# A change to a kernel

A Trainium2 kernel in raw Bass. Each change is traced through the code before it is run; then its result is given, and at the end why.

## The inputs

From the reference program:

~~~python
kernel_name = 'mk_gps_d1_gnn_r16_01db31'
~~~

The reference program's inputs, by name, type and shape:

~~~text
x: float32 [3125, 256]
src: int32 [53125]
dst: int32 [53125]
edge_weight: float32 [53125]
L0_gnn_W: float32 [256, 256]
L0_gnn_b: float32 [256]
L0_mix_Wq: float32 [256, 256]
L0_mix_Wk: float32 [256, 256]
L0_mix_Wv: float32 [256, 256]
L0_mix_Wm: float32 [256, 256]
L0_mix_W1: float32 [512, 512]
L0_mix_W2: float32 [512, 256]
L0_mix_g1: float32 [256]
L0_mix_b1: float32 [256]
L0_mix_g2: float32 [256]
L0_mix_b2: float32 [256]
L0_ffn_gate_w: float32 [256, 16]
L0_ffn_gate_b: float32 [16]
L0_ffn_w1: float32 [16, 256, 512]
L0_ffn_w2: float32 [16, 256, 512]
L0_ffn_w3: float32 [16, 512, 256]
~~~

## The kernel

This version passes the check below. Parts that the changes do not touch are left out, as marked.

~~~python
from contextlib import ExitStack
import concourse.bass as bass
from concourse import mybir
ALU = mybir.AluOpType
ACT = mybir.ActivationFunctionType
F32 = mybir.dt.float32
BF16 = mybir.dt.bfloat16
I32 = mybir.dt.int32
AX = mybir.AxisListType.X
DVE = (mybir.EngineType.DVE,)
PE = (mybir.EngineType.PE,)
SP = (mybir.EngineType.SP,)
P = 128
U = 5
LN_EPS = 1e-5
ATT_EPS = 1e-6
HEADS = 8
def gps_layer(nc, x, src, dst, edge_weight, gnn_W, gnn_b, Wq, Wk, Wv, Wm, W1, W2, g1, b1, g2, b2,
              gate_w, gate_b, ew1, ew2, ew3, out):
    N, C = x.shape
    KC = C // P
    NT = -(-N // P)
    LAST = N - (NT - 1) * P
    TURNS = NT // U
    E = src.shape[0]
    GE = 25
    EP = N // GE
    NG = E // (EP * GE)
    GT = -(-(EP * GE) // P)
    BINS = NT
    STEPS = GT + BINS - 1
    SU = 7
    PIECES = 7
    HID = W1.shape[1]
    HC = HID // P
    NE = gate_w.shape[1]
    EH = ew1.shape[2]
    EHC = EH // P
    ETILES = (2 * N + NE * (P - 1)) // P
    HD = C // HEADS
    HPC = P // HD
    DT = 3
    assert NT == U * TURNS and EP * GE * NG == E and STEPS % SU == 0 and ETILES % 2 == 0
    assert NG % 2 == 1 and (NT - 1) % DT == 0
    xn_rows = nc.dram_tensor("xn_rows", [N, C], F32).ap()
    slot_rows = nc.dram_tensor("slot_rows", [ETILES * P, C], F32).ap()
    expert_rows = nc.dram_tensor("expert_rows", [ETILES * P, C], F32).ap()
    with ExitStack() as ctx:
        def sb(name, shape, dt=F32):
            return ctx.enter_context(nc.sbuf_tensor(name, shape, dt))
        def sem(name):
            return ctx.enter_context(nc.semaphore(name))
        xn = sb("xn", [P, NT, C])
        xnT = sb("xnT", [P, KC, NT * P])
        agg = sb("agg", [P, NT, C])
        arena = sb("arena", [P, 2 * NT * C])
        rows = [arena[:, h * NT * C:h * NT * C + GT * C].rearrange("p (t c) -> p t c", c=C) for h in range(2)]
        ident = sb("ident", [P, P])
        iota_bins = sb("iota_bins", [P, NT * P], mybir.dt.int16)
        iota = sb("iota", [P, P])
        before = sb("before", [P, P])
# ... lines 62 to 76 left out
        KV = sb("KV", [P, KC, P + 1])
# ... lines 78 to 91 left out
        count = sb("count", [EP, 1 + BINS * GE])
# ... lines 93 to 95 left out
        ordered = sb("ordered", [P, PIECES, GT])
        place_i = sb("place_i", [EP, 3, GE], I32)
        place_f = sb("place_f", [EP, 2, GE])
        ends_i = sb("ends_i", [1, BINS], I32)
        meets = edge_i[0:1, :, :].rearrange("p a b -> p (a b)")[:, 0:STEPS * BINS].bitcast(F32).rearrange("p (a b) -> p a b", b=BINS)
        pair_f = sb("pair_f", [1, STEPS, 2])
        pairs = [sb(f"pairs{h}", [1, STEPS, 2], I32) for h in range(2)]
        gather_i = [sb(f"gather_i{h}", [P, GT], I32) for h in range(2)]
        node = [sb(f"node{h}", [P, GT]) for h in range(2)]
        weight = [sb(f"weight{h}", [P, GT]) for h in range(2)]
        hot = sb("hot", [P, SU, P])
        iota_i = sb("iota_i", [P, 64], I32)
        at = [NT * C]
        def ring(width, slots_=U, start=None):
            if start is not None:
                at[0] = start
            a = arena[:, at[0]:at[0] + slots_ * width].rearrange("p (s c) -> p s c", c=width)
            at[0] += slots_ * width
            return a
        tok = ring(C)
        feat = ring(C)
        neg = ring(C)
        wide = ring(2 * C)
        assert at[0] <= 2 * NT * C
        e_w1 = ring(KC * EH, 2, 0)
        e_w2 = ring(KC * EH, 2)
        e_w3 = ring(EHC * C, 2)
        e_x = ring(C, 2)
        e_xT = ring(C, 2)
        e_act = ring(EH, 2)
        e_hid = ring(EH, 2)
        e_y = ring(C, 2)
        assert at[0] <= 2 * NT * C
        x_again = ring(C, U, 0)
        nbr = ring(C)
        c_y1 = ring(C, DT, 0)
        c_y2 = ring(C, DT)
        c_out = ring(C, DT)
        s_x = ring(C, DT)
        squares = arena[:, 0:NT * C].rearrange("p (t c) -> p t c", c=C)
        r_at = [0]
        def routing(*shape, dt=F32):
            n = 1
            for s in shape:
                n *= s
            a = arena[:, r_at[0]:r_at[0] + n]
            r_at[0] += n
            if len(shape) == 2:
                a = a.rearrange("p (a b) -> p a b", b=shape[1])
            return a if dt == F32 else a.bitcast(dt)
        bank = [ctx.enter_context(nc.psum_tensor(f"bank{i}", [P, 512], F32)) for i in range(8)]
        x_loaded, edges_loaded, weights_loaded, zero_pad = sem("x_loaded"), sem("edges_loaded"), sem("weights_loaded"), sem("zero_pad")
        consts_ready, var_ready, std_ready, xn_ready, xn_stored = sem("consts_ready"), sem("var_ready"), sem("std_ready"), sem("xn_ready"), sem("xn_stored")
        gnn_turned, gnnT_ready = sem("gnn_turned"), sem("gnnT_ready")
        ring_tok, ring_turned, ring_feat, ring_kept = sem("ring_tok"), sem("ring_turned"), sem("ring_feat"), sem("ring_kept")
        ring_kv, ring_kv_sb, ring_kneg, ring_kexp, ring_k = sem("ring_kv"), sem("ring_kv_sb"), sem("ring_kneg"), sem("ring_kexp"), sem("ring_k")
        kv_part, kv_added, kvd_ready = sem("kv_part"), sem("kv_added"), sem("kvd_ready")
        counts_ready, prefix_ready, record_ready, ordered_ready, list_ready = sem("counts_ready"), sem("prefix_ready"), sem("record_ready"), sem("ordered_ready"), sem("list_ready")
        hot_ready, met, group_added = sem("hot_ready"), sem("met"), sem("group_added")
        gathered = [sem("gathered0"), sem("gathered1")]
        ordered_read = sem("ordered_read")
        x_back, x_base = sem("x_back"), sem("x_base")
        ring_q, ring_q_sb, ring_qneg, ring_qexp, ring_qelu = sem("ring_q"), sem("ring_q_sb"), sem("ring_qneg"), sem("ring_qexp"), sem("ring_qelu")
        ring_att, ring_msg, ring_msgT, ring_msgT_sb = sem("ring_att"), sem("ring_msg"), sem("ring_msgT"), sem("ring_msgT_sb")
        ring_mm, ring_mm_sb, ring_n1, ring_n1T, ring_n1T_sb = sem("ring_mm"), sem("ring_mm_sb"), sem("ring_n1"), sem("ring_n1T"), sem("ring_n1T_sb")
        ring_h, ring_h_sb, ring_h2, ring_h2_sb, ring_n2 = sem("ring_h"), sem("ring_h_sb"), sem("ring_h2"), sem("ring_h2_sb"), sem("ring_n2")
        ring_nbr, ring_nbrT, ring_nbrT_sb, ring_gnn, ring_x1, ring_x1_kept = sem("ring_nbr"), sem("ring_nbrT"), sem("ring_nbrT_sb"), sem("ring_gnn"), sem("ring_x1"), sem("ring_x1_kept")
        ring_n3, ring_n3_kept, ring_n3T, ring_n3T_sb, ring_gate, ring_logit = sem("ring_n3"), sem("ring_n3_kept"), sem("ring_n3T"), sem("ring_n3T_sb"), sem("ring_gate"), sem("ring_logit")
        mean_ready = [sem(f"mean{n}_ready") for n in range(3)]
        dev_ready = [sem(f"deviation{n}_ready") for n in range(3)]
        logits_neg, exp_ready, choice_counts, choice_prefix, slots_ready = sem("logits_neg"), sem("exp_ready"), sem("choice_counts"), sem("choice_prefix"), sem("slots_ready")
        slots_zeroed = sem("slots_zeroed")
# ... lines 168 to 174 left out
        def ready(t):
            return t + 1 + U
        def free(t):
            return t + 1
        def tile_of(a, i, j):
            return a[:].rearrange("p (a b) c -> p a b c", b=U)[:, bass.ds(i, 1), j, :].rearrange("p a c -> p (a c)")
        def xnT_of(k, i, j):
            return xnT[:, k, :].rearrange("p (a b c) -> p a b c", b=U, c=P)[:, bass.ds(i, 1), j, :].rearrange("p a c -> p (a c)")
        def edges_of(a, g):
            return a.rearrange("p (g c) -> p g c", c=GE)[:, bass.ds(g, 1), :].rearrange("p g c -> p (g c)")
        x_tiles = x[0:(NT - 1) * P, :].rearrange("(t p) c -> p t c", p=P)
        block = ctx.enter_context(nc.Block())
        @block.sync
        def _(sp):
            sp.dma_start(xn[:, 0:NT - 1, :], x_tiles).then_inc(x_loaded, 16)
            sp.wait_ge(zero_pad, 1)
            sp.dma_start(xn[0:LAST, NT - 1, :], x[(NT - 1) * P:N, :]).then_inc(x_loaded, 16)
            for a, b in ((src_i, src), (dst_i, dst), (wgt[:, :], edge_weight)):
                sp.dma_start(a, b.rearrange("(p c) -> p c", p=EP)).then_inc(edges_loaded, 16)
            chunks = "(k p) n -> p k n"
            loads = [(wkv[:, :, 0:C], Wk.rearrange(chunks, p=P)), (wkv[:, :, C:2 * C], Wv.rearrange(chunks, p=P)),
# ... lines 196 to 202 left out
            for a, b in loads:
                sp.dma_start(a, b).then_inc(weights_loaded, 16)
            with nc.allow_non_contiguous_dma(reason="two short columns"):
                for k in range(KC):
                    sp.dma_start(g1c[:, k:k + 1], g1[k * P:(k + 1) * P].rearrange("(p a) -> p a", a=1)).then_inc(weights_loaded, 16)
                    sp.dma_start(b1c[:, k:k + 1], b1[k * P:(k + 1) * P].rearrange("(p a) -> p a", a=1)).then_inc(weights_loaded, 16)
            sp.wait_ge(consts_ready, 1)
            sp.dma_start(slot_rows.rearrange("(p t) c -> p t c", p=P),
                         agg[:, 0, :].unsqueeze(1).to_broadcast([P, ETILES, C])).then_inc(slots_zeroed, 16)
            sp.wait_ge(xn_ready, 1)
            sp.dma_start(xn_rows[0:(NT - 1) * P, :].rearrange("(t p) c -> p t c", p=P), xn[:, 0:NT - 1, :]).then_inc(xn_stored, 16)
            sp.dma_start(xn_rows[(NT - 1) * P:N, :], xn[0:LAST, NT - 1, :]).then_inc(xn_stored, 16)
            sp.wait_ge(group_added, NG + 2)
            for i in range(TURNS):
                if i >= 1:
                    sp.wait_ge(ring_x1, ready(i * U - 1))
                sp.dma_start(x_again[:, 0:U - 1, :], x_tiles[:, i * U:i * U + U - 1, :]).then_inc(x_back, 16)
                if i < TURNS - 1:
                    sp.dma_start(x_again[:, U - 1, :], x_tiles[:, i * U + U - 1, :]).then_inc(x_back, 16)
                else:
                    sp.dma_start(x_again[0:LAST, U - 1, :], x[(NT - 1) * P:N, :]).then_inc(x_back, 16)
            sp.wait_ge(slots_ready, 1)
            for n in range(DT):
                sp.wait_ge(scattered[n], 32 * (NT - 1) // DT + (32 if n == 0 else 0))
            with sp.Fori(0, ETILES // 2) as i:
                for h in range(2):
                    e = nc.values_load(owner[0:1, :].rearrange("p (a b) -> p a b", b=2)[:, bass.ds(i, 1), h], engines=SP,
                                       min_val=0, max_val=NE - 1,
                                       skip_runtime_bounds_check_because="it is a minimum with NE - 1 of a count")
                    sp.wait_ge(e_hidden, 2 * i + h + 1)
                    sp.wait_ge(e_out, 2 * i + h + 1)
                    sp.nop(nofuse=True)
                    sp.dma_start(e_x[:, h, :], slot_rows.rearrange("(a b p) c -> a b p c", b=2, p=P)[bass.ds(i, 1), h, :, :]
# ... lines 236 to 240 left out
            for n in range(DT):
                sp.wait_ge(y_stored[n], 16 + 16 * (NT - 1) // DT + (16 if n == 0 else 0))
        @block.scalar
        def _(act):
# ... lines 245 to 257 left out
            with act.Fori(0, TURNS) as i:
                for j in range(U):
                    t = i * U + j
                    act.wait_ge(ring_turned, free(t))
                    act.nop(nofuse=True)
                    act.activation(tok[:, j, :], tile_of(xn, i, j), ACT.Copy).then_inc(ring_tok, 1)
                for j in range(U):
                    t = i * U + j
# ... lines 266 to 274 left out
            def deviations(n, i):
                act.wait_ge(mean_ready[n], i + 1)
                act.nop(nofuse=True)
                for j in range(U):
                    act.activation(neg[:, j, :], tok[:, j, :], ACT.Square, bias=tiny[:, 4, j:j + 1],
                                   accum_out=tiny[:, 5, j:j + 1])
                act.drain()
                act.activation(tiny[:, 6, 0:U], tiny[:, 5, 0:U], ACT.Sqrt, scale=1.0 / C, bias=epsc[:, 0:1]).then_inc(dev_ready[n], 1)
            act.wait_ge(weights_loaded, 16 * 16)
            act.wait_ge(group_added, NG + 2)
            with act.Fori(0, TURNS) as i:
                for j in range(U):
                    act.wait_ge(ring_q, ready(i * U + j))
# ... lines 288 to 317 left out
                for j in range(U):
                    act.activation(nbr[:, j, :], tile_of(agg, i, j), ACT.Copy).then_inc(ring_nbr, 1)
                deviations(1, i)
                for j in range(U):
# ... lines 322 to 324 left out
                for j in range(U):
                    act.wait_ge(ring_x1, ready(i * U + j))
                    act.nop(nofuse=True)
                    act.activation(tile_of(xn, i, j), tok[:, j, :], ACT.Copy, accum_out=tiny[:, 3, j:j + 1]).then_inc(ring_x1_kept, 1)
                deviations(2, i)
                for j in range(U):
# ... lines 331 to 356 left out
            act.wait_ge(y_summed, NT)
            act.dma_start(out[(NT - 1) * P:N, :], c_out[0:LAST, 0, :]).then_inc(y_stored[0], 16)
        @block.gpsimd
        def _(pool):
            for s in (ring_kept, ring_n3_kept):
                pool.sem_inc(s, U)
            for h in range(2):
                pool.sem_inc(e_stored[h], 16)
            pool.memset(xn[:, NT - 1, :], 0.0)
            pool.drain().then_inc(zero_pad, 1)
            pool.memset(epsc[:, :], LN_EPS)
            pool.memset(ones[:, :], 1.0)
            pool.memset(ident[:, :], 0.0)
            pool.memset(before[:, :], 1.0)
            pool.memset(valid[:, :], 1.0)
            pool.memset(KV[:, :, :], 0.0)
            pool.memset(KVd[:, :, :], 0.0)
            pool.memset(agg[:, :, :], 0.0)
            pool.memset(count[:, 0:1], 0.0)
            pool.drain()
            pool.affine_select(out=ident[:, :], in_=ident[:, :], compare_op=ALU.not_equal, fill=1.0, base=0,
                               pattern=[[-1, P]], channel_multiplier=1)
            pool.affine_select(out=before[:, :], in_=before[:, :], compare_op=ALU.is_gt, fill=0.0, base=0,
# ... lines 380 to 384 left out
            pool.drain().then_inc(consts_ready, 1)
            with pool.Fori(0, TURNS) as i:
                for j in range(U):
                    pool.wait_ge(ring_feat, ready(i * U + j))
                    pool.nop(nofuse=True)
                    for k in range(KC):
                        last = pool.tensor_copy(xnT_of(k, i, j), feat[:, j, k * P:(k + 1) * P])
                    last.then_inc(ring_kept, 1)
            def gather(g, h, wait_rows):
                pool.wait_ge(list_ready, g + 1)
                if wait_rows:
                    pool.wait_ge(group_added, g + 1)
                pool.nop(nofuse=True)
                for t in range(GT):
                    pool.indirect_dma_start(rows[h][:, t, :], None, xn_rows,
                                            bass.IndirectOffsetOnAxis(ap=gather_i[h][:, t:t + 1], axis=0)).then_inc(gathered[h], 16)
            pool.wait_ge(xn_stored, 32)
            pool.drain()
            pool.wait_ge(kvd_ready, 1)
            with pool.Fori(0, (NG - 1) // 2) as i:
                for h in range(2):
                    gather(2 * i + h, h, True)
            gather(NG - 1, 0, True)
            pool.wait_ge(weights_loaded, 16 * 16)
            pool.tensor_tensor(bias_row[:, 0, :], bias_row[:, 0, :], bias_row[:, 1, :], ALU.add)
            pool.drain()
            with pool.Fori(0, TURNS) as i:
                pool.wait_ge(x_back, 32 * i + 32)
                pool.nop(nofuse=True)
                for j in range(U):
                    pool.tensor_tensor(x_again[:, j, :], x_again[:, j, :], bias_row[:, 0, :], ALU.add)
                pool.drain()
                for j in range(U):
                    pool.tensor_tensor(x_again[:, j, :], x_again[:, j, :], tile_of(xn, i, j), ALU.add).then_inc(x_base, 1)
                for j in range(U):
                    pool.wait_ge(ring_n3, ready(i * U + j))
                    pool.wait_ge(ring_nbr, ready(i * U + j))
                    pool.nop(nofuse=True)
                    pool.tensor_copy(tile_of(agg, i, j), tok[:, j, :]).then_inc(ring_n3_kept, 1)
            pool.wait_ge(slots_ready, 1)
            pool.wait_ge(slots_zeroed, 16)
            def scatter(n, rows_n):
                for c in range(2):
                    pool.indirect_dma_start(slot_rows, bass.IndirectOffsetOnAxis(ap=s_at[0:rows_n, n, c:c + 1], axis=0),
                                            s_x[0:rows_n, n, :], None).then_inc(scattered[n], 16)
# ... lines 430 to 436 left out
            def collect(n, rows_n):
                for c, y in ((0, c_y1), (1, c_y2)):
                    pool.indirect_dma_start(y[0:rows_n, n, :], None, expert_rows,
                                            bass.IndirectOffsetOnAxis(ap=s_at[0:rows_n, n, c:c + 1], axis=0)).then_inc(y_gathered[n], 16)
            for h in range(2):
                pool.wait_ge(e_stored[h], 16 * (ETILES // 2 + 1))
# ... lines 443 to 450 left out
        def _(pe):
# ... lines 452 to 457 left out
            def turn(j, a):
                for k in range(KC):
                    last = pe.transpose(bank[j][:, k * P:(k + 1) * P], a[:, j, k * P:(k + 1) * P], ident[:, :])
                return last
            def project(j, w, n):
                for k in range(KC):
                    last = pe.matmul(bank[j][:, 0:n], feat[:, j, k * P:(k + 1) * P], w[:, k, 0:n],
                                     start=(k == 0), stop=(k == KC - 1))
                return last
# ... lines 467 to 472 left out
            with pe.Fori(0, TURNS) as i:
# ... lines 474 to 483 left out
                for j in range(U):
                    pe.wait_ge(ring_k, ready(i * U + j))
                    pe.nop(nofuse=True)
                    for m in range(KC):
                        k_m = wide[:, j, m * P:(m + 1) * P]
                        pe.matmul(bank[5 + m][:, 0:P], k_m, wide[:, j, C + m * P:C + (m + 1) * P],
                                  start=(j == 0), stop=(j == U - 1), skip_group_check=True)
                        mask = valid[:, :].rearrange("p (a b) -> p a b", b=U)[:, bass.ds(i, 1), j]
                        last = pe.matmul(bank[5 + m][:, P:P + 1], k_m, mask,
                                         start=False, stop=(j == U - 1), skip_group_check=True)
                last.then_inc(kv_part, 1)
            def order(g):
                pe.wait_ge(counts_ready, g + 1)
                pe.nop(nofuse=True)
                pe.matmul(bank[7][:, 0:BINS], before[0:EP, :], tiny[0:EP, 0, 0:BINS], start=True, stop=True)
                pe.matmul(bank[7][:, 32:32 + BINS], ones[0:EP, :], tiny[0:EP, 0, 0:BINS], start=True, stop=True)\
                    .then_inc(prefix_ready, 1)
                pe.wait_ge(record_ready, g + 1)
                pe.nop(nofuse=True)
                for c in range(GE):
                    last = pe.matmul(bank[7][:, 64:64 + PIECES * GT], in_slot[:, c, :], record[:, c, :, :].rearrange("p a b -> p (a b)"),
                                     start=(c == 0), stop=(c == GE - 1))
                last.then_inc(ordered_ready, 1)
            def add_up(g, g_half, h):
                pe.wait_ge(list_ready, g + 1)
                pe.wait_ge(gathered[h], 16 * GT * (g_half + 1))
                pe.nop(nofuse=True)
                with pe.Fori(0, STEPS // SU) as s:
                    _, pair = nc.values_load_multi_w_load_instructions(
                        pairs[h][0:1, :, :].rearrange("p (a b) c -> p a (b c)", b=SU)[:, bass.ds(s, 1), :].rearrange("p a c -> p (a c)"),
                        engines=PE, min_val=0, max_val=BINS - 1,
                        skip_runtime_bounds_check_because="bins and tiles are clipped when the list is made")
                    for k in range(SU):
                        pe.wait_ge(hot_ready, g * STEPS + s * SU + k + 1)
                        pe.nop(nofuse=True)
                        pe.matmul(bank[k][:, 0:C], hot[:, k, :], rows[h][:, bass.ds(pair[2 * k], 1), :].rearrange("p a c -> p (a c)"),
                                  start=True, stop=True).then_inc(met, 1)
            order(0)
            with pe.Fori(0, (NG - 1) // 2) as i:
                for h in range(2):
                    order(2 * i + h + 1)
                    add_up(2 * i + h, i, h)
            add_up(NG - 1, (NG - 1) // 2, 0)
            pe.wait_ge(group_added, NG + 2)
            with pe.Fori(0, TURNS) as i:
                for j in range(U):
                    pe.wait_ge(ring_logit, free(i * U + j))
# ... lines 531 to 620 left out
        def _(dve):
            for s in (ring_feat, ring_kneg, ring_k, ring_qneg, ring_qelu, ring_msg, ring_n1, ring_n2, ring_x1, ring_n3, ring_logit):
                dve.sem_inc(s, U)
            dve.sem_inc(kv_added, 1)
            dve.sem_inc(group_added, 2)
            for s in (e_feat, e_hidden):
                dve.sem_inc(s, 2)
            dve.wait_ge(x_loaded, 32)
            dve.tensor_reduce(tiny[:, 0, 0:NT], xn[:, :, :], AX, ALU.add)
            dve.drain()
            dve.tensor_scalar(tiny[:, 3, 0:NT], tiny[:, 0, 0:NT], -1.0 / C, None, ALU.mult)
            dve.drain()
            dve.tensor_tensor(xn[:, :, :], xn[:, :, :], tiny[:, 3, 0:NT].unsqueeze(2).to_broadcast([P, NT, C]), ALU.add)
            dve.drain()
            dve.tensor_tensor(squares, xn[:, :, :], xn[:, :, :], ALU.mult)
# ... lines 636 to 658 left out
            with dve.Fori(0, TURNS) as i:
# ... lines 660 to 666 left out
                for j in range(U):
                    dve.wait_ge(ring_kv_sb, ready(i * U + j))
                    dve.nop(nofuse=True)
                    dve.tensor_scalar(neg[:, j, :], wide[:, j, 0:C], 0.0, None, ALU.min).then_inc(ring_kneg, 1)
                for j in range(U):
                    dve.wait_ge(ring_kexp, ready(i * U + j))
# ... lines 673 to 682 left out
            for a in range(HPC):
                own = slice(a * HD, (a + 1) * HD)
                dve.tensor_copy(KVd[own, :, a * HD:(a + 1) * HD], KV[own, :, a * HD:(a + 1) * HD])
                dve.tensor_copy(KVd[own, :, P + a:P + a + 1], KV[own, :, P:P + 1])
            dve.drain().then_inc(kvd_ready, 1)
            iota_b = iota[:, 0:BINS]
            def order(g, h):
                dve.tensor_tensor(in_bin[:, :, :], edges_of(bin_f[:, :], g).unsqueeze(1).to_broadcast([EP, BINS, GE]),
                                  iota_b[0:EP, :].unsqueeze(2).to_broadcast([EP, BINS, GE]), ALU.is_equal)
                dve.drain()
                flat = in_bin[:, :, :].rearrange("p b c -> p (b c)")
                dve.tensor_tensor_scan(count[:, 1:1 + BINS * GE], flat, flat, 0.0, ALU.add, ALU.max)
                dve.drain()
                begin = count[:, 0:BINS * GE].rearrange("p (b c) -> p b c", c=GE)[:, :, 0]
                end = count[:, 1:1 + BINS * GE].rearrange("p (b c) -> p b c", c=GE)[:, :, GE - 1]
                dve.tensor_tensor(tiny[0:EP, 0, 0:BINS], end, begin, ALU.subtract).then_inc(counts_ready, 1)
                dve.wait_ge(prefix_ready, g + 1)
                dve.nop(nofuse=True)
                dve.tensor_copy(tiny[:, 1, 0:BINS], bank[7][:, 32:32 + BINS])
                dve.drain()
                dve.tensor_tensor_scan(tiny[:, 2, 0:BINS], tiny[:, 1, 0:BINS], tiny[:, 1, 0:BINS], 0.0, ALU.add, ALU.max)
                dve.drain()
                dve.tensor_tensor(tiny[:, 3, 0:BINS], tiny[:, 2, 0:BINS], tiny[:, 1, 0:BINS], ALU.subtract)
                dve.drain()
                dve.tensor_tensor(tiny[:, 3, 0:BINS], bank[7][:, 0:BINS], tiny[:, 3, 0:BINS], ALU.add)
                dve.drain()
                dve.scalar_tensor_tensor(tiny[0:EP, 3, 0:BINS], tiny[0:EP, 3, 0:BINS], 1.0, begin, ALU.subtract, ALU.subtract)
# ... lines 710 to 739 left out
                dve.tensor_tensor(meets[:, :, :], tiny[0:1, 4, 0:BINS].unsqueeze(1).to_broadcast([1, STEPS, BINS]),
                                  iota[0:1, 0:STEPS].unsqueeze(2).to_broadcast([1, STEPS, BINS]), ALU.is_lt)
                dve.drain()
                dve.tensor_reduce(pair_f[:, :, 1], meets[:, :, :], AX, ALU.add)
                dve.drain()
                dve.tensor_tensor(pair_f[:, :, 0], iota[0:1, 0:STEPS], pair_f[:, :, 1], ALU.subtract)
                dve.drain()
                dve.tensor_scalar(pair_f[:, :, 0], pair_f[:, :, 0], float(GT - 1), None, ALU.min)
                dve.tensor_scalar(pair_f[:, :, 1], pair_f[:, :, 1], float(BINS - 1), None, ALU.min)
                dve.drain()
                dve.tensor_copy(pairs[h][:, :, :], pair_f[:, :, :])
                dve.wait_ge(ordered_ready, g + 1)
                dve.nop(nofuse=True)
                dve.tensor_copy(ordered[:, :, :], bank[7][:, 64:64 + PIECES * GT].rearrange("p (a b) -> p a b", b=GT))
                dve.drain()
                dve.scalar_tensor_tensor(node[h][:, :], ordered[:, 0, :], float(P), ordered[:, 1, :], ALU.mult, ALU.add)
                dve.scalar_tensor_tensor(gather_i[h][:, :], ordered[:, 2, :], float(P), ordered[:, 3, :], ALU.mult, ALU.add)
                dve.tensor_tensor(weight[h][:, :], ordered[:, 6, :], ordered[:, 5, :], ALU.add)
                dve.drain()
                dve.tensor_tensor(weight[h][:, :], weight[h][:, :], ordered[:, 4, :], ALU.add)
                dve.drain().then_inc(list_ready, 1)
            AHEAD = 4
            def add_up(g, h):
                with dve.Fori(0, STEPS // SU) as s:
                    _, pair = nc.values_load_multi_w_load_instructions(
                        pairs[h][0:1, :, :].rearrange("p (a b) c -> p a (b c)", b=SU)[:, bass.ds(s, 1), :].rearrange("p a c -> p (a c)"),
                        engines=DVE, min_val=0, max_val=BINS - 1,
                        skip_runtime_bounds_check_because="bins and tiles are clipped when the list is made")
                    def make_hot(k):
                        dve.tensor_scalar(hot[:, k, :], iota_bins[:, :].rearrange("p (b c) -> p b c", c=P)[:, bass.ds(pair[2 * k + 1], 1), :]
                                          .rearrange("p a c -> p (a c)"),
                                          node[h][:, bass.ds(pair[2 * k], 1)], weight[h][:, bass.ds(pair[2 * k], 1)],
                                          ALU.is_equal, ALU.mult).then_inc(hot_ready, 1)
                    for k in range(SU + AHEAD):
                        if k < SU:
                            make_hot(k)
                        if k >= AHEAD:
                            k -= AHEAD
                            dve.drain()
                            dve.wait_ge(met, g * STEPS + s * SU + k + 1)
                            dve.nop(nofuse=True)
                            own = agg[:, bass.ds(pair[2 * k + 1], 1), :].rearrange("p a c -> p (a c)")
                            dve.tensor_tensor(own, bank[k][:, 0:C], own, ALU.add)
                dve.drain().then_inc(group_added, 1)
            dve.wait_ge(slots_zeroed, 16)
            order(0, 0)
            with dve.Fori(0, (NG - 1) // 2) as i:
                for h in range(2):
                    order(2 * i + h + 1, 1 - h)
                    add_up(2 * i + h, h)
            add_up(NG - 1, 0)
            def means(n, i, wait):
                dve.wait_ge(wait, ready(i * U + U - 1))
                dve.nop(nofuse=True)
                dve.tensor_scalar(tiny[:, 4, 0:U], tiny[:, 3, 0:U], -1.0 / C, None, ALU.mult).then_inc(mean_ready[n], 1)
            def normalise(n, i, done):
                dve.wait_ge(dev_ready[n], i + 1)
                dve.nop(nofuse=True)
                dve.reciprocal(tiny[:, 7, 0:U], tiny[:, 6, 0:U])
                dve.drain()
                for j in range(U):
                    dve.tensor_scalar(tok[:, j, :], tok[:, j, :], tiny[:, 4, j:j + 1], tiny[:, 7, j:j + 1], ALU.add, ALU.mult)\
                        .then_inc(done, 1)
            with dve.Fori(0, TURNS) as i:
                for j in range(U):
                    dve.wait_ge(ring_q_sb, ready(i * U + j))
                    dve.nop(nofuse=True)
                    dve.tensor_scalar(neg[:, j, :], wide[:, j, 0:C], 0.0, None, ALU.min).then_inc(ring_qneg, 1)
                for j in range(U):
                    dve.wait_ge(ring_qexp, ready(i * U + j))
# ... lines 810 to 835 left out
                for j in range(U):
                    dve.wait_ge(x_base, i * U + j + 1)
                    dve.nop(nofuse=True)
                    dve.tensor_tensor(tok[:, j, :], tok[:, j, :], x_again[:, j, :], ALU.add)
# ... lines 840 to 846 left out
                for j in range(U):
                    dve.wait_ge(ring_gate, ready(i * U + j))
                    dve.nop(nofuse=True)
                    dve.tensor_tensor(tile_of(logits, i, j), bank[j][:, 0:NE], gate_row[:, :], ALU.add).then_inc(ring_logit, 1)
            dve.drain()
            top = routing(NT)
# ... lines 853 to 856 left out
            def wide_of(a):
                return a.unsqueeze(2).to_broadcast([P, NT, NE])
# ... lines 859 to 900 left out
            end = run[:, 1:1 + NE * NT].rearrange("p (e t) -> p e t", t=NT)[:, :, NT - 1]
            dve.tensor_tensor(tiny[:, 0, 0:NE], end, begin, ALU.subtract).then_inc(choice_counts, 1)
            dve.wait_ge(choice_prefix, 1)
            tiles_i = routing(NE, dt=I32)
# ... lines 905 to 939 left out
            def slot_of(i, n):
                return slots[:, :, 0:NT - 1].rearrange("p c (a b) -> p c a b", b=DT)[:, :, bass.ds(i, 1), n].rearrange("p c a -> p (c a)")
            def dense_of(a, i, n):
                return a[:, 0:NT - 1, :].rearrange("p (a b) c -> p a b c", b=DT)[:, bass.ds(i, 1), n, :].rearrange("p a c -> p (a c)")
# ... lines 944 to 971 left out
            def combine(n, rows_n, x1, g_1, g_2):
                dve.scalar_tensor_tensor(c_out[0:rows_n, n, :], c_y1[0:rows_n, n, :], g_1, x1, ALU.mult, ALU.add)
                dve.drain()
                dve.scalar_tensor_tensor(c_out[0:rows_n, n, :], c_y2[0:rows_n, n, :], g_2, c_out[0:rows_n, n, :], ALU.mult, ALU.add)\
                    .then_inc(y_summed, 1)
            def gate_of(c, i, n):
                return gates[:, c, 0:NT - 1].rearrange("p (a b) -> p a b", b=DT)[:, bass.ds(i, 1), n]
# ... lines 979 to 994 left out
_INS = ['x', 'src', 'dst', 'edge_weight', 'L0_gnn_W', 'L0_gnn_b', 'L0_mix_Wq', 'L0_mix_Wk', 'L0_mix_Wv', 'L0_mix_Wm',
        'L0_mix_W1', 'L0_mix_W2', 'L0_mix_g1', 'L0_mix_b1', 'L0_mix_g2', 'L0_mix_b2', 'L0_ffn_gate_w', 'L0_ffn_gate_b',
        'L0_ffn_w1', 'L0_ffn_w2', 'L0_ffn_w3']
_OUTS = [((3125, 256), 'float32')]
def kernel(**inputs):
# ... lines 1000 to 1005 left out
    for name in _INS:
        a = _np.ascontiguousarray(inputs[name])
        arrays[f"in_{name}_dram"] = a
        args.append(nc.dram_tensor(f"in_{name}_dram", a.shape, _mybir.dt.from_np(a.dtype), kind="ExternalInput").ap())
    for i, (shape, dtype) in enumerate(_OUTS):
        dt = _mybir.dt.from_np(_np.dtype(dtype))
        args.append(nc.dram_tensor(f"out_{i}_dram", shape, dt, kind="ExternalOutput").ap())
# ... lines 1013 to 1016 left out
~~~

## The check

Each version is built for the chip and then run in the instruction-level simulator with its race detector on. The run must end, and the outputs must be finite and agree with the reference within bounds. A version can fail by a data race, a semaphore race, a deadlock, NaN or inf, wrong values, a read of memory that it has not written, or a refusal by the build. The simulator fills memory that was never written with NaN and refuses most reads of bytes that still belong to an earlier tile.

## Change 1, to the kernel above

~~~diff
--- before.py
+++ after.py
@@ -103,8 +103,8 @@
         gather_i = [sb(f"gather_i{h}", [P, GT], I32) for h in range(2)]
         node = [sb(f"node{h}", [P, GT]) for h in range(2)]
         weight = [sb(f"weight{h}", [P, GT]) for h in range(2)]
-        hot = sb("hot", [P, SU, P])
-        iota_i = sb("iota_i", [P, 64], I32)
+        zero = sb("zero", [P, P])
+        hot = xn[:, :, :].rearrange("p t c -> p (t c)")[:, 0:STEPS * P].rearrange("p (s k c) -> p s k c", k=SU, c=P)
         at = [NT * C]
         def ring(width, slots_=U, start=None):
             if start is not None:
@@ -128,6 +128,7 @@
         assert at[0] <= 2 * NT * C
         x_again = ring(C, U, 0)
         nbr = ring(C)
+        xn_again = ring(C)
         c_y1 = ring(C, DT, 0)
         c_y2 = ring(C, DT)
         c_out = ring(C, DT)
@@ -143,7 +144,11 @@
             if len(shape) == 2:
                 a = a.rearrange("p (a b) -> p a b", b=shape[1])
             return a if dt == F32 else a.bitcast(dt)
-        bank = [ctx.enter_context(nc.psum_tensor(f"bank{i}", [P, 512], F32)) for i in range(8)]
+        psum = ctx.enter_context(nc.psum_tensor("psum", [P, 8 * 512], F32))
+        bank = [psum[:, i * 512:(i + 1) * 512] for i in range(8)]
+        sums = psum[:, 0:BINS * P].rearrange("p (b c) -> p b c", c=P)
+        BPB = 512 // P
+        BANKS = -(-BINS // BPB)
         x_loaded, edges_loaded, weights_loaded, zero_pad = sem("x_loaded"), sem("edges_loaded"), sem("weights_loaded"), sem("zero_pad")
         consts_ready, var_ready, std_ready, xn_ready, xn_stored = sem("consts_ready"), sem("var_ready"), sem("std_ready"), sem("xn_ready"), sem("xn_stored")
         gnn_turned, gnnT_ready = sem("gnn_turned"), sem("gnnT_ready")
@@ -151,7 +156,7 @@
         ring_kv, ring_kv_sb, ring_kneg, ring_kexp, ring_k = sem("ring_kv"), sem("ring_kv_sb"), sem("ring_kneg"), sem("ring_kexp"), sem("ring_k")
         kv_part, kv_added, kvd_ready = sem("kv_part"), sem("kv_added"), sem("kvd_ready")
         counts_ready, prefix_ready, record_ready, ordered_ready, list_ready = sem("counts_ready"), sem("prefix_ready"), sem("record_ready"), sem("ordered_ready"), sem("list_ready")
-        hot_ready, met, group_added = sem("hot_ready"), sem("met"), sem("group_added")
+        hot_ready, met, flushed, group_added = sem("hot_ready"), sem("met"), sem("flushed"), sem("group_added")
         gathered = [sem("gathered0"), sem("gathered1")]
         ordered_read = sem("ordered_read")
         x_back, x_base = sem("x_back"), sem("x_base")
@@ -212,15 +217,17 @@
             sp.wait_ge(xn_ready, 1)
             sp.dma_start(xn_rows[0:(NT - 1) * P, :].rearrange("(t p) c -> p t c", p=P), xn[:, 0:NT - 1, :]).then_inc(xn_stored, 16)
             sp.dma_start(xn_rows[(NT - 1) * P:N, :], xn[0:LAST, NT - 1, :]).then_inc(xn_stored, 16)
-            sp.wait_ge(group_added, NG + 2)
+            sp.wait_ge(group_added, NG)
+            xn_tiles = xn_rows[0:(NT - 1) * P, :].rearrange("(t p) c -> p t c", p=P)
             for i in range(TURNS):
                 if i >= 1:
                     sp.wait_ge(ring_x1, ready(i * U - 1))
-                sp.dma_start(x_again[:, 0:U - 1, :], x_tiles[:, i * U:i * U + U - 1, :]).then_inc(x_back, 16)
-                if i < TURNS - 1:
-                    sp.dma_start(x_again[:, U - 1, :], x_tiles[:, i * U + U - 1, :]).then_inc(x_back, 16)
-                else:
-                    sp.dma_start(x_again[0:LAST, U - 1, :], x[(NT - 1) * P:N, :]).then_inc(x_back, 16)
+                for a, tiles, rest in ((x_again, x_tiles, x), (xn_again, xn_tiles, xn_rows)):
+                    sp.dma_start(a[:, 0:U - 1, :], tiles[:, i * U:i * U + U - 1, :]).then_inc(x_back, 16)
+                    if i < TURNS - 1:
+                        sp.dma_start(a[:, U - 1, :], tiles[:, i * U + U - 1, :]).then_inc(x_back, 16)
+                    else:
+                        sp.dma_start(a[0:LAST, U - 1, :], rest[(NT - 1) * P:N, :]).then_inc(x_back, 16)
             sp.wait_ge(slots_ready, 1)
             for n in range(DT):
                 sp.wait_ge(scattered[n], 32 * (NT - 1) // DT + (32 if n == 0 else 0))
@@ -281,7 +288,7 @@
                 act.drain()
                 act.activation(tiny[:, 6, 0:U], tiny[:, 5, 0:U], ACT.Sqrt, scale=1.0 / C, bias=epsc[:, 0:1]).then_inc(dev_ready[n], 1)
             act.wait_ge(weights_loaded, 16 * 16)
-            act.wait_ge(group_added, NG + 2)
+            act.wait_ge(group_added, NG)
             with act.Fori(0, TURNS) as i:
                 for j in range(U):
                     act.wait_ge(ring_q, ready(i * U + j))
@@ -366,6 +373,7 @@
             pool.drain().then_inc(zero_pad, 1)
             pool.memset(epsc[:, :], LN_EPS)
             pool.memset(ones[:, :], 1.0)
+            pool.memset(zero[:, :], 0.0)
             pool.memset(ident[:, :], 0.0)
             pool.memset(before[:, :], 1.0)
             pool.memset(valid[:, :], 1.0)
@@ -390,10 +398,10 @@
                     for k in range(KC):
                         last = pool.tensor_copy(xnT_of(k, i, j), feat[:, j, k * P:(k + 1) * P])
                     last.then_inc(ring_kept, 1)
-            def gather(g, h, wait_rows):
+            def gather(g, h, first):
                 pool.wait_ge(list_ready, g + 1)
-                if wait_rows:
-                    pool.wait_ge(group_added, g + 1)
+                if not first:
+                    pool.wait_ge(group_added, g - 1)
                 pool.nop(nofuse=True)
                 for t in range(GT):
                     pool.indirect_dma_start(rows[h][:, t, :], None, xn_rows,
@@ -401,21 +409,23 @@
             pool.wait_ge(xn_stored, 32)
             pool.drain()
             pool.wait_ge(kvd_ready, 1)
-            with pool.Fori(0, (NG - 1) // 2) as i:
+            gather(0, 0, True)
+            gather(1, 1, True)
+            with pool.Fori(0, (NG - 3) // 2) as i:
                 for h in range(2):
-                    gather(2 * i + h, h, True)
-            gather(NG - 1, 0, True)
+                    gather(2 * i + h + 2, h, False)
+            gather(NG - 1, 0, False)
             pool.wait_ge(weights_loaded, 16 * 16)
             pool.tensor_tensor(bias_row[:, 0, :], bias_row[:, 0, :], bias_row[:, 1, :], ALU.add)
             pool.drain()
             with pool.Fori(0, TURNS) as i:
-                pool.wait_ge(x_back, 32 * i + 32)
+                pool.wait_ge(x_back, 64 * i + 64)
                 pool.nop(nofuse=True)
                 for j in range(U):
                     pool.tensor_tensor(x_again[:, j, :], x_again[:, j, :], bias_row[:, 0, :], ALU.add)
                 pool.drain()
                 for j in range(U):
-                    pool.tensor_tensor(x_again[:, j, :], x_again[:, j, :], tile_of(xn, i, j), ALU.add).then_inc(x_base, 1)
+                    pool.tensor_tensor(x_again[:, j, :], x_again[:, j, :], xn_again[:, j, :], ALU.add).then_inc(x_base, 1)
                 for j in range(U):
                     pool.wait_ge(ring_n3, ready(i * U + j))
                     pool.wait_ge(ring_nbr, ready(i * U + j))
@@ -492,39 +502,56 @@
                         last = pe.matmul(bank[5 + m][:, P:P + 1], k_m, mask,
                                          start=False, stop=(j == U - 1), skip_group_check=True)
                 last.then_inc(kv_part, 1)
-            def order(g):
+            def prefix(g):
                 pe.wait_ge(counts_ready, g + 1)
                 pe.nop(nofuse=True)
                 pe.matmul(bank[7][:, 0:BINS], before[0:EP, :], tiny[0:EP, 0, 0:BINS], start=True, stop=True)
                 pe.matmul(bank[7][:, 32:32 + BINS], ones[0:EP, :], tiny[0:EP, 0, 0:BINS], start=True, stop=True)\
                     .then_inc(prefix_ready, 1)
+            def reorder(g):
                 pe.wait_ge(record_ready, g + 1)
                 pe.nop(nofuse=True)
                 for c in range(GE):
                     last = pe.matmul(bank[7][:, 64:64 + PIECES * GT], in_slot[:, c, :], record[:, c, :, :].rearrange("p a b -> p (a b)"),
                                      start=(c == 0), stop=(c == GE - 1))
                 last.then_inc(ordered_ready, 1)
-            def add_up(g, g_half, h):
+            def add_up(g, g_half, h, ordering):
                 pe.wait_ge(list_ready, g + 1)
                 pe.wait_ge(gathered[h], 16 * GT * (g_half + 1))
                 pe.nop(nofuse=True)
-                with pe.Fori(0, STEPS // SU) as s:
-                    _, pair = nc.values_load_multi_w_load_instructions(
-                        pairs[h][0:1, :, :].rearrange("p (a b) c -> p a (b c)", b=SU)[:, bass.ds(s, 1), :].rearrange("p a c -> p (a c)"),
-                        engines=PE, min_val=0, max_val=BINS - 1,
-                        skip_runtime_bounds_check_because="bins and tiles are clipped when the list is made")
-                    for k in range(SU):
-                        pe.wait_ge(hot_ready, g * STEPS + s * SU + k + 1)
-                        pe.nop(nofuse=True)
-                        pe.matmul(bank[k][:, 0:C], hot[:, k, :], rows[h][:, bass.ds(pair[2 * k], 1), :].rearrange("p a c -> p (a c)"),
-                                  start=True, stop=True).then_inc(met, 1)
-            order(0)
-            with pe.Fori(0, (NG - 1) // 2) as i:
+                for c in range(KC):
+                    for s in range(STEPS // SU):
+                        _, pair = nc.values_load_multi_w_load_instructions(
+                            pairs[h][0:1, s * SU:(s + 1) * SU, :].rearrange("p a b -> p (a b)"),
+                            engines=PE, min_val=0, max_val=BINS - 1,
+                            skip_runtime_bounds_check_because="bins and tiles are clipped when the list is made")
+                        for k in range(SU):
+                            n = s * SU + k
+                            if n % BPB == 0 and n // BPB < BANKS:
+                                b = n // BPB
+                                pe.wait_ge(flushed, (g * KC + c) * BANKS + b + 1)
+                                pe.nop(nofuse=True)
+                                pe.matmul(bank[b][:, 0:2], zero[:, :], ident[:, 0:2], start=True, stop=True)
+                            if c == 0:
+                                pe.wait_ge(hot_ready, g * STEPS + n + 1)
+                                pe.nop(nofuse=True)
+                            pe.matmul(sums[:, bass.ds(pair[2 * k + 1], 1), :].rearrange("p a c -> p (a c)"), hot[:, s, k, :],
+                                      rows[h][:, bass.ds(pair[2 * k], 1), c * P:(c + 1) * P].rearrange("p a c -> p (a c)"),
+                                      start=False, stop=True, skip_group_check=True).then_inc(met, 1)
+                            if ordering and c == KC - 1 and n == SU + 3:
+                                prefix(g + 2)
+                if ordering:
+                    reorder(g + 2)
+            for g in range(2):
+                prefix(g)
+                reorder(g)
+            with pe.Fori(0, (NG - 3) // 2) as i:
                 for h in range(2):
-                    order(2 * i + h + 1)
-                    add_up(2 * i + h, i, h)
-            add_up(NG - 1, (NG - 1) // 2, 0)
-            pe.wait_ge(group_added, NG + 2)
+                    add_up(2 * i + h, i, h, True)
+            add_up(NG - 3, (NG - 3) // 2, 0, True)
+            add_up(NG - 2, (NG - 3) // 2, 1, False)
+            add_up(NG - 1, (NG - 1) // 2, 0, False)
+            pe.wait_ge(group_added, NG)
             with pe.Fori(0, TURNS) as i:
                 for j in range(U):
                     pe.wait_ge(ring_logit, free(i * U + j))
@@ -622,7 +649,7 @@
             for s in (ring_feat, ring_kneg, ring_k, ring_qneg, ring_qelu, ring_msg, ring_n1, ring_n2, ring_x1, ring_n3, ring_logit):
                 dve.sem_inc(s, U)
             dve.sem_inc(kv_added, 1)
-            dve.sem_inc(group_added, 2)
+            dve.sem_inc(flushed, BANKS)
             for s in (e_feat, e_hidden):
                 dve.sem_inc(s, 2)
             dve.wait_ge(x_loaded, 32)
@@ -686,7 +713,7 @@
                 dve.tensor_copy(KVd[own, :, P + a:P + a + 1], KV[own, :, P:P + 1])
             dve.drain().then_inc(kvd_ready, 1)
             iota_b = iota[:, 0:BINS]
-            def order(g, h):
+            def count_bins(g):
                 dve.tensor_tensor(in_bin[:, :, :], edges_of(bin_f[:, :], g).unsqueeze(1).to_broadcast([EP, BINS, GE]),
                                   iota_b[0:EP, :].unsqueeze(2).to_broadcast([EP, BINS, GE]), ALU.is_equal)
                 dve.drain()
@@ -696,6 +723,8 @@
                 begin = count[:, 0:BINS * GE].rearrange("p (b c) -> p b c", c=GE)[:, :, 0]
                 end = count[:, 1:1 + BINS * GE].rearrange("p (b c) -> p b c", c=GE)[:, :, GE - 1]
                 dve.tensor_tensor(tiny[0:EP, 0, 0:BINS], end, begin, ALU.subtract).then_inc(counts_ready, 1)
+            def make_records(g):
+                begin = count[:, 0:BINS * GE].rearrange("p (b c) -> p b c", c=GE)[:, :, 0]
                 dve.wait_ge(prefix_ready, g + 1)
                 dve.nop(nofuse=True)
                 dve.tensor_copy(tiny[:, 1, 0:BINS], bank[7][:, 32:32 + BINS])
@@ -746,10 +775,11 @@
                 dve.drain()
                 dve.tensor_scalar(pair_f[:, :, 0], pair_f[:, :, 0], float(GT - 1), None, ALU.min)
                 dve.tensor_scalar(pair_f[:, :, 1], pair_f[:, :, 1], float(BINS - 1), None, ALU.min)
-                dve.drain()
-                dve.tensor_copy(pairs[h][:, :, :], pair_f[:, :, :])
+            def make_list(g, h):
+                dve.drain()
                 dve.wait_ge(ordered_ready, g + 1)
                 dve.nop(nofuse=True)
+                dve.tensor_copy(pairs[h][:, :, :], pair_f[:, :, :])
                 dve.tensor_copy(ordered[:, :, :], bank[7][:, 64:64 + PIECES * GT].rearrange("p (a b) -> p a b", b=GT))
                 dve.drain()
                 dve.scalar_tensor_tensor(node[h][:, :], ordered[:, 0, :], float(P), ordered[:, 1, :], ALU.mult, ALU.add)
@@ -758,36 +788,45 @@
                 dve.drain()
                 dve.tensor_tensor(weight[h][:, :], weight[h][:, :], ordered[:, 4, :], ALU.add)
                 dve.drain().then_inc(list_ready, 1)
-            AHEAD = 4
-            def add_up(g, h):
+            def make_hot(h):
                 with dve.Fori(0, STEPS // SU) as s:
                     _, pair = nc.values_load_multi_w_load_instructions(
                         pairs[h][0:1, :, :].rearrange("p (a b) c -> p a (b c)", b=SU)[:, bass.ds(s, 1), :].rearrange("p a c -> p (a c)"),
                         engines=DVE, min_val=0, max_val=BINS - 1,
                         skip_runtime_bounds_check_because="bins and tiles are clipped when the list is made")
-                    def make_hot(k):
-                        dve.tensor_scalar(hot[:, k, :], iota_bins[:, :].rearrange("p (b c) -> p b c", c=P)[:, bass.ds(pair[2 * k + 1], 1), :]
+                    for k in range(SU):
+                        dve.tensor_scalar(hot[:, bass.ds(s, 1), k, :].rearrange("p a c -> p (a c)"),
+                                          iota_bins[:, :].rearrange("p (b c) -> p b c", c=P)[:, bass.ds(pair[2 * k + 1], 1), :]
                                           .rearrange("p a c -> p (a c)"),
                                           node[h][:, bass.ds(pair[2 * k], 1)], weight[h][:, bass.ds(pair[2 * k], 1)],
                                           ALU.is_equal, ALU.mult).then_inc(hot_ready, 1)
-                    for k in range(SU + AHEAD):
-                        if k < SU:
-                            make_hot(k)
-                        if k >= AHEAD:
-                            k -= AHEAD
-                            dve.drain()
-                            dve.wait_ge(met, g * STEPS + s * SU + k + 1)
-                            dve.nop(nofuse=True)
-                            own = agg[:, bass.ds(pair[2 * k + 1], 1), :].rearrange("p a c -> p (a c)")
-                            dve.tensor_tensor(own, bank[k][:, 0:C], own, ALU.add)
+            def flush(g, c):
+                for b in range(BANKS):
+                    own = slice(b * BPB, min((b + 1) * BPB, BINS))
+                    dve.wait_ge(met, (g * KC + c) * STEPS + min((b + 1) * BPB + GT - 1, STEPS))
+                    dve.nop(nofuse=True)
+                    dve.tensor_tensor(agg[:, own, c * P:(c + 1) * P], sums[:, own, :], agg[:, own, c * P:(c + 1) * P], ALU.add)\
+                        .then_inc(flushed, 1)
+            def add_up(g, h, ordering):
+                make_hot(h)
+                for c in range(KC):
+                    if ordering and c == KC - 1:
+                        count_bins(g + 2)
+                        make_records(g + 2)
+                    flush(g, c)
                 dve.drain().then_inc(group_added, 1)
-            dve.wait_ge(slots_zeroed, 16)
-            order(0, 0)
-            with dve.Fori(0, (NG - 1) // 2) as i:
+                if ordering:
+                    make_list(g + 2, h)
+            for g in range(2):
+                count_bins(g)
+                make_records(g)
+                make_list(g, g)
+            with dve.Fori(0, (NG - 3) // 2) as i:
                 for h in range(2):
-                    order(2 * i + h + 1, 1 - h)
-                    add_up(2 * i + h, h)
-            add_up(NG - 1, 0)
+                    add_up(2 * i + h, h, True)
+            add_up(NG - 3, 0, True)
+            add_up(NG - 2, 1, False)
+            add_up(NG - 1, 0, False)
             def means(n, i, wait):
                 dve.wait_ge(wait, ready(i * U + U - 1))
                 dve.nop(nofuse=True)
~~~

### Trace

1. The diff, hunk by hunk.
   - `hot` moves from its own tensor into columns 0:6272 of `xn`; `iota_i` is dropped and `zero` [128,128] added.
   - Ring `xn_again` is added in the arena.
   - One PSUM tensor replaces eight; `sums` covers 3200 columns; `BPB`, `BANKS` appear.
   - Semaphore `flushed` is added.
   - SP: group wait becomes `NG`, and `xn_again` loads on `x_back`.
   - ACT: `group_added` wait becomes `NG`.
   - Pool: memset of `zero`; `gather` waits `group_added` g-1; `x_back` threshold 64; `xn_again` replaces `xn` as operand.
   - PE: `order` splits into `prefix`/`reorder`; `add_up` accumulates in `sums`.
   - DVE preamble: `flushed` preset to `BANKS`, and the `group_added` preset goes.
   - DVE: `order` splits into `count_bins`/`make_records`/`make_list`; `make_hot` and `flush` replace the inner loop; `dve.wait_ge(slots_zeroed, 16)` goes.

2. Constants: N=3125, C=256, so KC=2, NT=25, LAST=53, TURNS=5. EP=125, GE=25, GT=25, BINS=25, STEPS=49, BPB=4, BANKS=7. `hot` needs 49*128=6272 of the 6400 columns of `xn`. SBUF shrinks: 3584+256 bytes leave and 512 arrive. `xn_again` lies at arena 2560..3840, below `tok` at 6400. Whether unseen lines name `iota_i` cannot be settled (partly left out: kernel).

3. Is every `sums` product inside one bank? Bin n occupies 128 columns and four fill 512 exactly; bin 24 is columns 3072..3200, in bank 6. Bank 7 stays for ordering. Each output is one bank or less.

4. Does accumulation start clean? At n=0,4,...,24 PE runs `pe.matmul(bank[b][:, 0:2], zero[:, :], ident[:, 0:2], start=True, stop=True)`. The Trainium skill's page on PSUM says a first-flag matmul clears the written-bits over the whole 2 KiB bank on the quadrants written. The output spans 128 partitions, so all four are cleared. Columns 0:2 hold zero; every other column is overwritten by its first `start=False` product. `zero` is filled by Pool before `consts_ready`, far ahead of PE's use. If the walk over (tile, bin) advances at most one bin per step, as the clips and `meets` imply, every bin gets a product, so no unwritten column is flushed.

5. Does DVE ever read a bank PE is still writing? The pair at step n has tile+bin=n. Bank b's last bin 4b+3 can meet tile 24 at n=4b+27, hence count 4b+28. `min((b + 1) * BPB + GT - 1, STEPS)` gives 28 for b=0, 48 for b=5, and 49 for b=6. At n=28 PE's bin is at least 4, in bank 1. The other way, bin is at most n, so at n=4b PE waits before it first touches bank b. For g=0,c=0 the thresholds are 1..7 and the preset is 7; for c=1,b=0 the threshold is 8, reached by the first flush. For g=1,c=0 thresholds are 15..21, after both flushes of g=0. No bank conflict.

6. Can PE and DVE block each other over ordering? DVE: `make_hot`, `flush(g,0)`, `count_bins`, then `make_records` waiting `prefix_ready`. PE issues `prefix(g + 2)` at c=1, n=10, needing `flushed` only for b=0..2 of c=0, all done. PE then finishes c=1 with b=3..6 of c=0 also flushed, and waits `record_ready` in `reorder`. DVE reaches that increment without `met` of c=1 in the printed lines (partly left out: order). `flush(g,1)` then has its 49, and `make_list` has `ordered_ready`. No cycle. At the tail, NG-3 orders NG-1, and the last two order nothing.

7. Gather reuse: g=2 waits `group_added` 1, posted after group 0's final flush, whose `met` covers every read of `rows[0]`. For g=NG-1 the wait is NG-2, after group NG-3. `pairs[h]`, `node[h]`, `weight[h]` and `gather_i[h]` are rewritten by `make_list(g + 2, h)` only after that flush. `hot` for g+1 is rewritten after `met` reached all 98 of group g. These close.

8. `x_back`: four DMAs a turn, 64. Next turn's loads wait for `ring_x1` of the whole turn, which follows `x_base`, which follows Pool's read of `xn_again`. Slot 4 on the last turn keeps old rows 53..127, finite from turn 3, as `x_again` already did. SP's read of `xn_rows` follows `group_added`, whose chain passes through Pool's `wait_ge(xn_stored, 32)`. Closed.

9. Who still reads `xn` when DVE first writes `hot`? Readers: ACT's copies to `tok` in the first ring phase, which DVE follows through that phase's `ring_kv_sb` waits; and the store to DRAM:
   `sp.dma_start(xn_rows[0:(NT - 1) * P, :]..., xn[:, 0:NT - 1, :]).then_inc(xn_stored, 16)` and the second for 53 rows.
   The printed waiter on `xn_stored` is Pool: `pool.wait_ge(xn_stored, 32)`, after its `xnT` loop. Does that reach DVE before `make_hot(0)`? DVE's path is `kvd_ready`, then for g=0 and 1: `count_bins`, `prefix_ready`, `ordered_ready`, `list_ready`, then `make_hot`. `prefix_ready` and `ordered_ready` come from PE, which waits only `counts_ready` and `record_ready`, both DVE's. Pool's `gathered` is waited by PE in `add_up`, and DVE sees that only through `met` in `flush`, after all 49 hot tiles are written. So the writes to `xn` columns 0:6272 have no printed edge from the DMA's read of the same bytes. In the old code `hot` was a tensor of its own, so no such edge was needed, and lines 636-658 had no reason to hold one.

10. Does `xn_ready` supply the order? No; it lets SP start the read and says nothing of its end. The Trainium skill on DMA states that the completion semaphore at its full count is the author's ordering. DVE waits on it nowhere printed. With thousands of cycles of ring work in between, the bytes would likely be right, but nothing orders them.

11. The removed `dve.wait_ge(slots_zeroed, 16)` guarded DVE's writes to `agg` against the SP broadcast that reads `agg[:, 0, :]`. `flush(0, 0)` writes `agg[:, 0:4, 0:128]`. Its chain is `met`, `gathered`, Pool's `xn_stored`. That is a different semaphore, of later DMAs on the same queue, and the Trainium skill says DMA completion is not FIFO per issuing engine. Pool's own wait on `slots_zeroed` comes only after routing. The strongly ordered increment on the shared engines may cover it physically; as a stated edge it is weak. This is a second candidate, later than step 9's.

12. Weighing: PSUM accumulation, flush counts, gather reuse and the ordering pipeline all close. Two orders are missing: the DMA reading `xn` against the first write of `hot`, and the zeroing DMA reading `agg` against the first flush. The first is met earliest and has no edge on any schedule in the printed lines. The forecast is a reported data race on `xn` at `make_hot` of group 0, with an unseen wait in the omitted DVE lines as the chief way to a pass.

Verdict before the run: it fails with a data race (chance of passing: 20 in 100).

### Result

The version failed with a data race.

~~~text
RaceCondition: Single-core race (core 0)
WRITE(xn) without proper synchronization with prior op READ(xn) that updates xn_stored to 16, but this WRITE only waited on xn_stored >= 0. The prior op is SDMA packets on HWDGE queue of SP (qSPDynamicHW) engines 0,1,2,3,4,5,6,7,8,9,10,11,12,13,14,15 (#22 on engine 0).
Prior Instruction I-77 :  SP DMACopy wait:S[xn_ready]>=1 out=[dt.float32@xn_rows_set:[[256, 128], [32768, 24], [1, 256]]] in=[dt.float32@xn_set:[[6400, 128], [256, 24], [1, 256]]] queue=qSPDynamicHW mode=Copy oob_is_err=True cce_op=AluOpType.bypass single_packet=False ant_dge_precooked=True  update:S[xn_stored]+=16
Current Instruction I-12617 : DVE TensorScalarPtr out=[dt.float32@xn_set:R[DVE_tmp_12615][[6400, 128], [1, 128]]] in=[dt.int16@iota_bins_set:R[DVE_tmp_12622][[3200, 128], [1, 128]], dt.float32@node0_set:R[DVE_tmp_12626][[25, 128], [1, 1]], dt.float32@weight0_set:R[DVE_tmp_12628][[25, 128], [1, 1]]] op0=AluOpType.is_equal reverse0=False op1=AluOpType.mult reverse1=False apply_transpose=False is_tensor_scalar_addr=False is_scalar_tensor_tensor=False is_tensor_tensor_scan=False negate_second_output=False  update:S[hot_ready]++1
~~~

## Trying a fix

Step 9 found this fault: instruction I-12617 is the first `hot` write into `xn`, I-77 the SP store that raises `xn_stored` by 16, and DVE had waited for 0. Two stores need 32 on DVE. Step 11's lost `slots_zeroed` wait is the same slip and returns too.

~~~diff
--- before.py
+++ after.py
@@ -818,4 +818,6 @@
                 if ordering:
                     make_list(g + 2, h)
+            dve.wait_ge(xn_stored, 32)
+            dve.wait_ge(slots_zeroed, 16)
             for g in range(2):
                 count_bins(g)
~~~

Both waits stand before `make_hot` and `flush` of group 0, so every store that reads `xn` and the broadcast that reads `agg` have ended. SP starts them on `consts_ready` and `xn_ready`, both raised earlier, so no cycle arises, and no count or space changes. What remains is a hidden fault: an unseen reader of `xn`, a left-out use of `iota_i`, or a bank order in a left-out line. The printed bank and flush orders recount cleanly. Chance of passing: 85 in 100.

The patched version passed the check.

The pass confirms that DVE's wait on `xn_stored` ends the race on `xn` in the simulator; the patched version was not run on a chip. It cures the fault. The `slots_zeroed` wait was never tested alone, and the try is wrong to call its loss the same slip: `flush(0, 0)` already follows `xn_stored` at 32 through Pool's wait, `gathered` and `met`. The broadcast and the first store both have 128 partitions as their slowest dimension and so run on all 16 engines of SP's queue. Within one ring a later packet's write comes after an earlier packet's read, so the store's increments follow the broadcast's reads of `agg`. The added wait is harmless but not needed for that order. Placed before `count_bins(0)`, the `xn_stored` wait gives up overlap of the stores with the ordering of groups 0 and 1; just before the following `Fori` would also serve.

## Why change 1 failed

The deciding rule is the Trainium skill's on DMA: a writer of bytes that a DMA reads is ordered after it by its completion semaphore at the full count, and here two stores of 16 make 32. In the kernel before the change `hot` was a tensor of its own, so DVE wrote nothing there that a store still read. On a chip the order is equally absent; whether the store would really still be reading after the long ring work is not run, and harm seems unlikely.

The trace in hindsight. The forecast was right. Step 9 decided it, and step 10 gave the rule. Recounted: 49*128=6272, thresholds 28, 48 and 49, preset 7, and four DMAs of 16 making 64 all stand. Step 12's doubt about an unseen wait is settled by ">= 0". Steps 11 and 12 are wrong on the second candidate: step 11 calls its order weak and step 12 calls it missing, but `xn_stored` at 32 reaches `flush(0, 0)` through the chain that step 11 names, and the first store's writes come after the broadcast's reads in each of the 16 rings. That DMA completion is not FIFO does not undo this, for only the broadcast's reads of `agg` matter here. Neither run tests it alone. Steps 2, 4 and 6 rested on left-out lines: uses of `iota_i`, the walk over bins, and the record increment; the pass of the patched version supports all three in the simulator.

To carry over. When a scratch buffer is moved onto a tensor that a DMA issued by SP still reads, as here, check that the engine writing the scratch waits, itself or through a chain completed before its first write, for that DMA's full semaphore count, or for the full count of a later DMA that runs on every ring the first one used.
